# Second sweep of the GNN kernel: the stored-weight group's query-key product and head factors kept in PSUM instead of SBUF

A Trainium2 kernel in raw Bass, reviewed for correctness before it was run.

## The reference

~~~python
import numpy as np
import jax
import jax.numpy as jnp
def _softmax(x, axis=-1):
    return jax.nn.softmax(x, axis=axis)
def _gelu(x):
    return jax.nn.gelu(x, approximate=True)
def _silu(x):
    return jax.nn.silu(x)
def _sigmoid(x):
    return jax.nn.sigmoid(x)
def _layernorm(x, axis=-1, eps=1e-05):
    m = jnp.mean(x, axis=axis, keepdims=True)
    v = jnp.var(x, axis=axis, keepdims=True)
    return (x - m) / jnp.sqrt(v + eps)
def _scatter_add(tgt, idx, src, axis=0):
    return tgt.at[idx].add(src)
def _segment_sum(src, seg, n):
    return jax.ops.segment_sum(src, seg, n)
kernel_name = 'mk_gnn_resnorm_d2_gnn_r32_9cefbe'
def setup_inputs(seed: int=0):
    np.random.seed(seed)
    _w = jnp.asarray
    def _rec_inputs():
        import jax
        import jax.numpy as jnp
        _gk = jax.random.key(seed)
        x = -0.0003713 + 1 * jax.random.normal(jax.random.fold_in(_gk, 1), (3125, 128), jnp.float32)
        _s = jax.random.randint(jax.random.fold_in(_gk, 2), (50000,), 0, 3125, jnp.int32)
        _d = jax.random.randint(jax.random.fold_in(_gk, 3), (50000,), 0, 3125, jnp.int32)
        _loop = jnp.arange(3125, dtype=jnp.int32)
        src = jnp.concatenate([_s, _d, _loop])
        dst = jnp.concatenate([_d, _s, _loop])
        _o = jnp.argsort(dst, stable=True)
        src = src[_o]
        dst = dst[_o]
        edge_attr_32 = 0.000189758 + 1.00013 * jax.random.normal(jax.random.fold_in(_gk, 12), (103125, 32), jnp.float32)
        edge_attr_64 = -8.16379e-05 + 0.999858 * jax.random.normal(jax.random.fold_in(_gk, 13), (103125, 64), jnp.float32)
        edge_weight = jax.random.uniform(jax.random.fold_in(_gk, 15), (103125,), jnp.float32, 0.0, 1)
        return (x, src, dst, edge_attr_32, edge_attr_64, edge_weight)
    x, src, dst, edge_attr_32, edge_attr_64, edge_weight = _rec_inputs()
    def _L0_gnn_setup():
        import jax, jax.numpy as jnp
        import numpy as np
        N_NODES = 3125
        N_EDGES = 50000
        D_IN = 128
        D_OUT = 128
        key = jax.random.key(seed)
        k1, k2, k3 = jax.random.split(key, 3)
        x = jax.random.normal(k1, (N_NODES, D_IN), dtype=jnp.float32)
        edge_index = jax.random.randint(k2, (2, N_EDGES), 0, N_NODES, dtype=jnp.int64)
        limit = float(np.sqrt(6.0 / (D_IN + D_OUT)))
        weight = jax.random.uniform(k3, (D_IN, D_OUT), dtype=jnp.float32, minval=-limit, maxval=limit)
        bias = jnp.zeros((D_OUT,), dtype=jnp.float32)
        return {'x': x, 'edge_index': edge_index, 'weight': weight, 'bias': bias}
    _L0_gnn_all = _L0_gnn_setup()
    _L0_gnn_in = {k: v for k, v in _L0_gnn_all.items() if k in ('weight', 'bias')}
    del _L0_gnn_all
    def _L1_gnn_setup():
        import jax, jax.numpy as jnp
        import numpy as np
        N_NODES = 3125
        N_EDGES = 50000
        D = 128
        H = 8
        HD = D // H
        RAD_IN, SPH_IN, HID = (64, 32, 256)
        AVG_NUM_NEIGHBORS = 16.0
        def _mlp(x, w0, b0, w1, b1):
            return jax.nn.silu(x @ w0 + b0) @ w1 + b1
        key = jax.random.key(seed)
        ks = jax.random.split(key, 16)
        def glorot(k, shape):
            fan_in, fan_out = (shape[0], shape[1])
            s = jnp.sqrt(2.0 / (fan_in + fan_out))
            return jax.random.normal(k, shape, dtype=jnp.float32) * s
        return {'node_feats': jax.random.normal(ks[0], (N_NODES, D), dtype=jnp.float32), 'edge_feats': jax.random.normal(ks[1], (N_EDGES, RAD_IN), dtype=jnp.float32), 'chi_scalar': jax.random.normal(ks[2], (N_EDGES, SPH_IN), dtype=jnp.float32), 'cutoffs': jax.random.uniform(ks[3], (N_EDGES,), dtype=jnp.float32), 'senders': jax.random.randint(ks[4], (N_EDGES,), 0, N_NODES, dtype=jnp.int32), 'receivers': jax.random.randint(ks[5], (N_EDGES,), 0, N_NODES, dtype=jnp.int32), 'rad_w0': glorot(ks[6], (RAD_IN, HID)), 'rad_b0': jnp.zeros((HID,), jnp.float32), 'rad_w1': glorot(ks[7], (HID, D)), 'rad_b1': jnp.zeros((D,), jnp.float32), 'sph_w0': glorot(ks[8], (SPH_IN, HID)), 'sph_b0': jnp.zeros((HID,), jnp.float32), 'sph_w1': glorot(ks[9], (HID, D)), 'sph_b1': jnp.zeros((D,), jnp.float32), 'wq': glorot(ks[10], (D, D)), 'wk': glorot(ks[11], (D, D)), 'wv': glorot(ks[12], (D, D))}
    _L1_gnn_all = _L1_gnn_setup()
    _L1_gnn_in = {k: v for k, v in _L1_gnn_all.items() if k in ('rad_w0', 'rad_b0', 'rad_w1', 'rad_b1', 'sph_w0', 'sph_b0', 'sph_w1', 'sph_b1', 'wq', 'wk', 'wv')}
    del _L1_gnn_all
    return {'x': x, 'src': src, 'dst': dst, 'edge_attr_32': edge_attr_32, 'edge_attr_64': edge_attr_64, 'edge_weight': edge_weight, 'L0_gnn_weight': _L0_gnn_in['weight'], 'L0_gnn_bias': _L0_gnn_in['bias'], 'L1_gnn_rad_w0': _L1_gnn_in['rad_w0'], 'L1_gnn_rad_b0': _L1_gnn_in['rad_b0'], 'L1_gnn_rad_w1': _L1_gnn_in['rad_w1'], 'L1_gnn_rad_b1': _L1_gnn_in['rad_b1'], 'L1_gnn_sph_w0': _L1_gnn_in['sph_w0'], 'L1_gnn_sph_b0': _L1_gnn_in['sph_b0'], 'L1_gnn_sph_w1': _L1_gnn_in['sph_w1'], 'L1_gnn_sph_b1': _L1_gnn_in['sph_b1'], 'L1_gnn_wq': _L1_gnn_in['wq'], 'L1_gnn_wk': _L1_gnn_in['wk'], 'L1_gnn_wv': _L1_gnn_in['wv']}
def reference(x, src, dst, edge_attr_32, edge_attr_64, edge_weight, L0_gnn_weight, L0_gnn_bias, L1_gnn_rad_w0, L1_gnn_rad_b0, L1_gnn_rad_w1, L1_gnn_rad_b1, L1_gnn_sph_w0, L1_gnn_sph_b0, L1_gnn_sph_w1, L1_gnn_sph_b1, L1_gnn_wq, L1_gnn_wk, L1_gnn_wv):
    import jax
    import jax.numpy as jnp
    def _L0_gnn_ref(x, edge_index, weight, bias):
        import jax, jax.numpy as jnp
        import numpy as np
        N_NODES = 3125
        N_EDGES = 50000
        D_IN = 128
        D_OUT = 128
        num_nodes = x.shape[0]
        src = edge_index[0]
        dst = edge_index[1]
        deg = jax.ops.segment_sum(jnp.ones_like(src, dtype=x.dtype), src, num_segments=num_nodes)
        deg_safe = jnp.where(deg > 0, deg, jnp.ones_like(deg))
        deg_inv_sqrt = jnp.where(deg > 0, jax.lax.rsqrt(deg_safe), jnp.zeros_like(deg))
        norm = deg_inv_sqrt[src] * deg_inv_sqrt[dst]
        h = x @ weight
        msgs = norm[:, None] * h[src]
        out = jax.ops.segment_sum(msgs, dst, num_segments=num_nodes)
        return out + bias
    def _L1_gnn_ref(node_feats, edge_feats, chi_scalar, cutoffs, senders, receivers, rad_w0, rad_b0, rad_w1, rad_b1, sph_w0, sph_b0, sph_w1, sph_b1, wq, wk, wv):
        import jax, jax.numpy as jnp
        import numpy as np
        N_NODES = 3125
        N_EDGES = 50000
        D = 128
        H = 8
        HD = D // H
        RAD_IN, SPH_IN, HID = (64, 32, 256)
        AVG_NUM_NEIGHBORS = 16.0
        def _mlp(x, w0, b0, w1, b1):
            return jax.nn.silu(x @ w0 + b0) @ w1 + b1
        n_nodes = node_feats.shape[0]
        w_ij = _mlp(edge_feats, rad_w0, rad_b0, rad_w1, rad_b1)
        w_ij = w_ij + _mlp(chi_scalar, sph_w0, sph_b0, sph_w1, sph_b1)
        w_ij = w_ij.reshape(-1, H, HD)
        q = (node_feats @ wq).reshape(-1, H, HD)[receivers]
        k = (node_feats @ wk).reshape(-1, H, HD)[senders]
        alpha = (q * w_ij * k).sum(axis=-1) / jnp.sqrt(jnp.float32(HD))
        alpha = alpha * cutoffs[:, None]
        v = (node_feats @ wv).reshape(-1, H, HD)[senders]
        out = jax.ops.segment_sum(alpha[..., None] * v, receivers, num_segments=n_nodes) / AVG_NUM_NEIGHBORS
        return out.reshape(n_nodes, D)
    edge_index = jnp.stack([src, dst])
    x = _layernorm(x + _L0_gnn_ref(x, edge_index, L0_gnn_weight, L0_gnn_bias), axis=-1)
    x = _layernorm(x + _L1_gnn_ref(x, edge_attr_64, edge_attr_32, edge_weight, src, dst, L1_gnn_rad_w0, L1_gnn_rad_b0, L1_gnn_rad_w1, L1_gnn_rad_b1, L1_gnn_sph_w0, L1_gnn_sph_b0, L1_gnn_sph_w1, L1_gnn_sph_b1, L1_gnn_wq, L1_gnn_wk, L1_gnn_wv), axis=-1)
    return x
_drawn_inputs = setup_inputs
def setup_inputs(seed=0):
    import zlib
    import numpy as np
    out = dict(_drawn_inputs(seed))
    spreads = {'L0_gnn_bias': (0.0, 0.1),
     'L1_gnn_rad_b0': (0.0, 0.553),
     'L1_gnn_rad_b1': (0.0, 0.358),
     'L1_gnn_sph_b0': (0.0, 0.582),
     'L1_gnn_sph_b1': (0.0, 0.339)}
    factors = {}
    for name, (base, spread) in spreads.items():
        noise = np.random.default_rng([zlib.crc32(name.encode()), seed]).standard_normal(out[name].shape)
        drawn = base * np.exp(spread * noise) if base else spread * noise
        out[name] = jnp.asarray(drawn.astype(out[name].dtype))
    for name, factor in factors.items():
        out[name] = (out[name] * factor).astype(out[name].dtype)
    return out
~~~

## The kernel before

This version passed the check below.

Parts that the change does not touch are left out, as marked.

~~~python
from contextlib import ExitStack
import concourse.bass as bass
from concourse import mybir
P = 128
WIN = 42
PARTS = 3
DIGITS = 64
TILES = 4
GE = P * TILES
HEADS, HD = 8, 16
RAD, SPH, HID = 64, 32, 256
EPS = 1e-5
AVG_NEIGHBORS = 16.0
UNROLL = 4
FIRST, LAST = 3, 2
UNROLL1, LAST1 = 8, 8
UNROLL2, LAST2 = 4, 4
CHUNK = 4
LO = P
NARROW = 12
KEY0 = 128
WIDE = 112
SPANS = 3
SPAN_BATCHES = 12
CLOSE = 8
GATHERED = 7
HOTS = 6
# ... lines 28 to 32 left out
ALU = mybir.AluOpType
ACT = mybir.ActivationFunctionType
AX = mybir.AxisListType
# ... lines 36 to 83 left out
def at(eng, value):
    return value if isinstance(value, int) else eng.snap(value)
def ds(start, size):
    return bass.DynSlice(start, size)
def build(nc, x, x_pad, src_idx, src_e, dst_e, dst_row, dst_first, cut_e, rad_t, sph_t, w_l0, b_l0, rad_w0, rad_b0,
          rad_w1, rad_b1, sph_w0, sph_b0, sph_w1, sph_b1, wq, wk, wv, out):
    N, D = x.shape
    NB = x_pad.shape[1]
    NP = NB * P
    G = dst_row.shape[0]
    COLS = G * TILES
    WINDOWS1, WINDOWS2 = -(-NP // NARROW), -(-NP // WIN)
    QROWS = PARTS * WIN
    PAIRS = G // 2
    UNITS = (PAIRS + 1) // 2
    COLS1 = UNITS * GATHERED + 1
    DENSE = COLS - COLS1
    COUNTED = DENSE // 2
    assert DENSE % 2 == 0 and COUNTED == 9 * (UNITS - 1) // 2
    KEYS = NB * NARROW
    LEN = 2 * SPAN_BATCHES
    PRODUCTS = -(-COUNTED // (SPANS * SPAN_BATCHES))
    assert UNROLL1 == CLOSE and 2 * SPANS * SPAN_BATCHES == 9 * CLOSE and PRODUCTS == (UNITS - 2) // CLOSE + 1
    MLPS2 = G - UNITS
    DEG_COLS = 18
    DEG_STEPS = -(-COLS // DEG_COLS)
    assert (DEG_STEPS - FIRST - LAST) % UNROLL == 0
    CHUNKS = -(-NB // CHUNK)
    XS_DVE = 0, NB * 3 // 10, NB * 6 // 10
    XS_ACT = NB * 6 // 10, NB * 8 // 10, NB
    HI = NP // DIGITS
    with ExitStack() as ctx:
        def sb(name, shape, dt=F32):
            return ctx.enter_context(nc.sbuf_tensor(name, shape, dt))
        def shared(name, shape, dt):
            with nc.sbuf_tensor(name, shape, dt) as tile:
                return tile
        def sem(name):
            return ctx.enter_context(nc.semaphore(name))
        def sems(name, k):
            return [sem(f"{name}{i}") for i in range(k)]
        relrow_d = nc.dram_tensor("relrow_d", (G, GE), BF16).ap()
        xs_d = nc.dram_tensor("xs_d", (NP, D), F32).ap()
        kv_d = nc.dram_tensor("kv_d", (NP, 2 * D), F32).ap()
        w_d = nc.dram_tensor("w_d", (PAIRS * P, TILES * D), F32).ap()
        q_d = nc.dram_tensor("q_d", (NP + WIN, PARTS, D), BF16).ap()
        acc = sb("acc", [P, NP + WIDE])
        nodes = sb("nodes", [P, NB, D])
        rounded = shared("rounded", [P, RING2 * TILES * 2 * D], F32R)
        arena = sb("arena", [P, RING2 * TILES * 2 * D])
        spare = shared("spare", [P, SPANS * NB * WIDE], F32)
        count = sb("count", [P, SPANS * NB * WIDE], F32R)
        xs_hi = shared("xs_hi", [P, NB, D], F32R)
        late = sb("late", [P, 3 * 2 * GE + GE + 64])
        idx = sb("idx", [P, 4, 2 * TILES], I32)
        onehot = sb("onehot", [P, 2, 2 * TILES + 2, WIN])
        qwin = sb("qwin", [P, 2, D], BF16)
        xraw = sb("xraw", [RAD, 3, 2, GE])
        xsplit = sb("xsplit", [P, 2, 2, GE], F32R)
        hid = sb("hid", [P, 2, 4, GE])
        w_sb = sb("w_sb", [P, 2, TILES * D])
        red = sb("red", [P, 2, TILES, HEADS])
        alpha = sb("alpha", [P, TILES, HEADS])
        rel0 = sb("rel0", [P, COLS])
        rel1 = sb("rel1", [P, COLS1])
        rel = sb("rel", [P, COLS])
        cut = sb("cut", [P, COLS])
        relrow0 = sb("relrow0", [PAIRS, 2, GE])
        relrow = sb("relrow", [PAIRS, 2, GE], BF16)
        base_f = sb("base_f", [P, PAIRS])
        base_i = sb("base_i", [1, PAIRS], I32)
        base1_f = sb("base1_f", [P, UNITS])
        base1_i = sb("base1_i", [1, UNITS], I32)
        off = sb("off", [P, 1])
        passes_i = sb("passes_i", [1, 2], I32)
        spread = sb("spread", [P, 8])
        tile_f = sb("tile_f", [P, DENSE])
        coff = sb("coff", [P, DENSE])
        coff_i = sb("coff_i", [1, DENSE // 2], I32)
        span_f = sb("span_f", [1, PRODUCTS * SPANS])
        span_i = sb("span_i", [1, PRODUCTS * SPANS], I32)
        near = sb("near", [P, DENSE])
        hi8 = sb("hi8", [P, DENSE])
        key = sb("key", [P, DENSE])
        low_f = sb("low_f", [P, DENSE])
        iota_key = sb("iota_key", [P, KEYS], BF16)
        low_hot = sb("low_hot", [P, 2 * HOTS, LO], BF16)
        key_hot = sb("key_hot", [P, 2 * HOTS, KEYS], BF16)
        iota_win = sb("iota_win", [P, WIN])
        iota_part = sb("iota_part", [P, 1])
        iota_row = sb("iota_row", [1, WIN, PARTS])
        ident = sb("ident", [P, P])
        ones = sb("ones", [P, P])
# ... lines 177 to 200 left out
        def part_i(tile, at, n):
            return tile[:, at:at + n].bitcast(I32), at + n
        prod, to = part(late, 0, 2 * TILES * D)
        prod = prod.rearrange("p (k f) -> p k f", k=2)
        msg, to = part(late, to, 2 * TILES * D)
        msg = msg.rearrange("p (k t f) -> p k t f", k=2, t=TILES)
        relrow_sb, to = part_bf(late, to, 4 * GE)
        relrow_sb = relrow_sb.rearrange("p (k e) -> p k e", k=4)
        onehot_t, to = part_bf(late, to, 2 * GE)
        onehot_t = onehot_t.rearrange("p (k e) -> p k e", k=2)
        dst_ei, to = part_i(late, 0, COLS)
        half_i, to = part_i(late, to, 2 * DENSE)
        half_i = half_i.rearrange("p (k e) -> p k e", k=2)
        tile_i, to = part_i(late, to, COLS)
        dst_rowi, to = part_i(late, to, 2 * GE)
        dst_rowi = dst_rowi[0:PAIRS, :].rearrange("p (k e) -> p k e", k=2)
        base_bi, to = part_i(late, to, PAIRS)
        gath1, to = part(arena, 0, 4 * TILES * D)
        gath1 = gath1.rearrange("p (k f) -> p k f", k=4)
        xs_sb, to = part(arena, to, NB * D)
        xs_sb = xs_sb.rearrange("p (b f) -> p b f", b=NB)
        check, to = part(arena, to, COLS + 2 * DENSE)
        src_i, to = part_i(arena, to, COLS)
        dig_i, _ = part_i(arena, 0, 2 * COLS)
        dig_i = dig_i.rearrange("p (k e) -> p k e", k=2)
        hi_hot, to = part_bf(arena, 0, 4 * HI * DEG_COLS)
        hi_hot = hi_hot.rearrange("p (k t a) -> p k t a", k=4, t=DEG_COLS)
        lo_hot, to = part_bf(arena, 4 * TILES * D, 4 * DIGITS * DEG_COLS)
        lo_hot = lo_hot.rearrange("p (k t a) -> p k t a", k=4, t=DEG_COLS)
        digits = hid[:, :, :, :].rearrange("p a b c -> p (a b c)")
        dig, to = part_bf(digits, 0, 4 * DEG_STEPS * DEG_COLS)
        dig = dig.rearrange("p (j c k) -> p j c k", j=2, k=2)
        gath2 = arena[:, :].rearrange("p (k f) -> p k f", k=RING2)
        counts = count[:, :].rearrange("p (k h w) -> p k h w", k=SPANS, h=NB)
        q_rest = prod
        q_parts, to = part_bf(spare, 0, 4 * 3 * CHUNK * D)
        xs_lo = rounded[:, 4 * TILES * D:4 * TILES * D + NB * D].rearrange("p (b f) -> p b f", b=NB)
        q_parts = q_parts.rearrange("p (k t f) -> p k t f", k=4, t=3)
        kv_out = arena[:, 0:4 * CHUNK * 2 * D].rearrange("p (c b f) -> p c b f", c=4, b=CHUNK)
        def blocks(c):
            return range(CHUNK * c, min(NB, CHUNK * (c + 1)))
        bank = [ctx.enter_context(nc.psum_tensor(f"bank{i}", [P, 512], F32)) for i in range(8)]
        hid1_ps, hid2_ps = bank[0:4], bank[0:3]
        w1_ps, w2_ps = bank[4:5], bank[3:5]
        count_ps = bank[5:7]
        sum1_ps = bank[7][:, 0:WIN]
        span_ps = bank[7][:, 3 * WIN:3 * WIN + SPANS * WIDE]
        q_ps = bank[5:7]
        sum2_ps = bank[7][:, 0:WIN]
        s_dst = sem("s_dst")
        s_dig = sem("s_dig")
        s_src = sem("s_src")
        s_wts = sem("s_wts")
        s_const = sem("s_const")
        s_part = sem("s_part")
        s_whi = sem("s_whi")
        s_cast = sem("s_cast")
        s_table = sem("s_table")
        s_split = sem("s_split")
        s_biased = sem("s_biased")
        s_pre = sem("s_pre")
        s_set = sem("s_set")
        s_viol = sem("s_viol")
        s_hot = sem("s_hot")
        s_degmm = sem("s_degmm")
        s_degp = sem("s_degp")
        s_xsa = sem("s_xsa")
        s_xs = sem("s_xs")
        s_bias = sem("s_bias")
        s_biasc = sem("s_biasc")
        s_pass1 = sem("s_pass1")
        s_fill = sem("s_fill")
        s_batch = sem("s_batch")
        s_count = sem("s_count")
# ... lines 275 to 319 left out
        s_q = sem("s_q")
        s_qk = sem("s_qk")
        s_qkw = sem("s_qkw")
        s_red = sem("s_red")
        s_al = sem("s_al")
# ... lines 325 to 336 left out
        WEIGHTS = 16 * 19
# ... lines 338 to 346 left out
        def tiles1(s):
            return GATHERED + (1 if s.is_last() else 0)
        def gathered1(s, j):
            return (s.turn(2) + 1) * 16 * (TILES - j) + (16 if j and s.is_last() else 0)
        def batches(s):
            if s.is_last():
# ... lines 353 to 370 left out
        def _(sp):
# ... lines 372 to 382 left out
            for j, b in enumerate((rad_b0, sph_b0)):
                sp.dma_start(b0[:, 2 * j:2 * j + 2], b.rearrange("(c p) -> p c", p=P),
                              allow_slow_non_contiguous=True).then_inc(s_wts, 16)
            for j, w in enumerate((rad_w1, sph_w1)):
                sp.dma_start(w1[:, 2 * j:2 * j + 2, :], w.rearrange("(c p) f -> p c f", p=P)).then_inc(s_wts, 16)
# ... lines 388 to 410 left out
            def store_weights(s):
                row = at(sp, s.n * P)
                sp.wait_ge(s_wcopy, s.tick + 1)
                sp.dma_start(w_d[ds(row, P), :],
                             w_sb[:, s.slot(2), :]).then_inc(s_wstore[s.slot(2)], 16)
            def load_idx1(s):
                first, n = at(sp, s.n * GATHERED), tiles1(s)
# ... lines 418 to 469 left out
            def load_weights(s):
                row = at(sp, s.n * P)
                if not s.before(2):
                    sp.wait_ge(s_qkw, (s - 2).sub(4, 0, G).tick + 1)
                sp.dma_start(w_sb[:, s.slot(2), :], w_d[ds(row, P), :]).then_inc(s_wload[s.slot(2)], 16)
            def first_loads(p):
                sp.wait_ge(s_rows, p + 1)
# ... lines 477 to 492 left out
            for c in range(CHUNKS):
                n, rows = len(blocks(c)), slice(blocks(c)[0] * P, (blocks(c)[-1] + 1) * P)
                sp.wait_ge(s_lo, c + 1)
                for part in range(PARTS):
# ... lines 497 to 499 left out
                    if c == 1:
                        sp.dma_start(q_d[NP:NP + WIN, part, :],
                                     q_parts[0:WIN, 1, part, 0:D]).then_inc(s_qt[1], 16)
            def sweep2(s):
                mlps, first = mlps2(s), s.sub(4, 0, G)
# ... lines 505 to 525 left out
            def next_loads(p):
# ... lines 527 to 534 left out
                sp.dma_start(relrow_d.rearrange("(p j) e -> p j e", j=2), relrow[:, :, :]).then_inc(s_relrow, 16)
                sp.wait_ge(s_qkw, p * G + G)
                sp.sem_inc(s_sp_pass, 1)
                load_weights(s)
# ... lines 539 to 558 left out
            if N % P:
                sp.dma_start(out[N // P * P:N, :], nodes[0:N % P, N // P, :]).then_inc(s_out, 16)
            sp.wait_ge(s_out, 16 * (-(-(N // P) // CHUNK) + (1 if N % P else 0)))
        @block.gpsimd
        def _(pool):
            pool.iota(check[:, 0:KEYS], [[1, KEYS]], base=-KEY0, channel_multiplier=0,
                      allow_small_or_imprecise_dtypes=True).then_inc(s_const, 1)
            pool.wait_ge(s_const, 1)
            pool.tensor_copy(iota_key[:, :], check[:, 0:KEYS]).then_inc(s_const, 1)
            pool.memset(dig[:, :, COLS:DEG_STEPS * DEG_COLS, :], 255.0).then_inc(s_const, 1)
            pool.iota(iota_win[:, :], [[1, WIN]], base=0, channel_multiplier=0,
                      allow_small_or_imprecise_dtypes=True).then_inc(s_const, 1)
            pool.iota(iota_row[:, :, :], [[PARTS, WIN], [0, PARTS]], base=0, channel_multiplier=0,
                      allow_small_or_imprecise_dtypes=True).then_inc(s_const, 1)
            pool.memset(ones[:, :], 1.0).then_inc(s_const, 1)
            pool.memset(onehot[:, :, :, :], 0.0).then_inc(s_fill, 1)
# ... lines 575 to 678 left out
        def _(act):
# ... lines 680 to 721 left out
            act.wait_ge(s_bias, 1)
            act.activation(b1_full[:, :], bank[4][:, 0:D], ACT.Copy).then_inc(s_biasc, 1)
            act.wait_ge(s_biasc, 1)
            def seed_bias(w_ps, mlp):
# ... lines 726 to 750 left out
            def sweep1(s):
# ... lines 752 to 755 left out
                if not s.before(2):
                    act.wait_ge(s_wstore[s.slot(2)], ((s - 2).round(2) + 1) * 16)
                act.activation(w_sb[:, s.slot(2), :], w1_ps[0][:, :], ACT.Copy).then_inc(s_wcopy, 1)
                if not s.is_last():
                    act.wait_ge(s_wcopy, s.tick + 1)
# ... lines 761 to 779 left out
            def copy_transposes(c):
                act.wait_ge(s_tr, c + 1)
                cols = slice(0, len(blocks(c)) * P)
                own = slice(blocks(c)[0] * P, (blocks(c)[-1] + 1) * P)
                act.activation(acc[:, own], bank[2 + c % 2][:, cols], ACT.Copy).then_inc(s_trc, 1)
            def q_hi(c):
                cols = slice(0, len(blocks(c)) * D)
                act.wait_ge(s_projq, c + 1)
                if c >= 4:
                    act.wait_ge(s_qt[c % 4], 48 * (c // 4) + (48 if c % 4 == 1 else 0))
                act.activation(q_parts[:, c % 4, 0, cols], bank[4 + c % 2][:, cols], ACT.Copy).then_inc(s_hi, 1)
            def q_mid(c):
                cols = slice(0, len(blocks(c)) * D)
                act.wait_ge(s_rest, c + 1)
                act.activation(q_parts[:, c % 4, 1, cols], q_rest[:, c % 2, cols], ACT.Copy).then_inc(s_mid, 1)
            def copy_kv(c):
                if c >= 4:
                    act.wait_ge(s_kvt[c % 4], c // 4 * 16)
                for b in blocks(c)[::2]:
                    n = min(2, NB - b)
                    act.wait_ge(s_proj, b + n)
                    act.activation(kv_out[:, c % 4, b % CHUNK:b % CHUNK + n, :].rearrange("p b f -> p (b f)"),
                                   bank[6 + b // 2 % 2][:, 0:n * 2 * D], ACT.Copy).then_inc(s_projc, 1)
            def layer0_row(b):
                return nodes[:, b, :]
# ... lines 805 to 842 left out
        def _(pe):
# ... lines 844 to 856 left out
            pe.wait_ge(s_const, 8)
            pe.matmul(bank[4][:, :], ones[0:2, :], b1_wide, start=True, stop=True).then_inc(s_bias, 1)
            pe.wait_ge(s_pre, PRE.viol)
            pe.matmul(bank[0][:, 0:1], ones[:, :], small[:, 2:3], start=True, stop=True).then_inc(s_viol, 1)
            pe.wait_ge(s_pre, PRE.passes)
            n_pass1, n_pass2 = passes(pe, 1), passes(pe, 2)
# ... lines 863 to 880 left out
            def layer2(s, mlp, w_ps, chunks=range(4)):
# ... lines 882 to 889 left out
                for c in chunks:
                    pe.wait_ge(mlp.s_silu, s.tick * 4 + c + 1)
                    for t in range(TILES):
                        mm = pe.matmul(w_ps[:, t * D:(t + 1) * D], hid[:, b, c, t * P:(t + 1) * P], w1[:, c, :],
                                       start=False, stop=(c == 3), skip_group_check=True)
                if 3 in chunks:
                    mm.then_inc(mlp.s_w, 1)
            def add_tile(rows, b, k, n):
                return pe.matmul(bank[7][:, 0:3 * WIN], rows, onehot[:, b, k:k + 3, :].rearrange("p t n -> p (t n)"),
                                 start=(k == 0), stop=(k == n - 1), skip_group_check=True)
            def sum1(s):
                b = s.slot(2)
# ... lines 902 to 922 left out
            def sum_spans(added):
                pe.wait_ge(s_add, added)
                for h in range(NB):
                    for xs in (xs_hi, xs_lo):
                        mm = pe.matmul(span_ps, xs[:, h, :], counts[:, :, h, :], start=(h == 0 and xs is xs_hi),
                                       stop=(h == NB - 1 and xs is xs_lo), skip_group_check=True)
                mm.then_inc(s_span, 1)
            def sweep1(s):
# ... lines 931 to 933 left out
                if s.is_last():
                    pe.wait_ge(s_acc1, s.tick)
                    sum_spans((s.p + 1) * COUNTED)
                else:
                    count_batch(own[0])
                    layer1(s + 1, mlp1)
# ... lines 940 to 956 left out
            def convolve(c):
                if c >= 2:
                    pe.wait_ge(s_row, blocks(c - 2)[-1] + 1)
                for b in blocks(c):
                    at = b % CHUNK * D
                    mm = pe.matmul(bank[c % 2][:, at:at + D], acc[:, b * P:(b + 1) * P], w_l0_sb[:, :],
                                   start=True, stop=True, skip_group_check=True)
                mm.then_inc(s_conv, 1)
            def transpose(c):
                if c >= 2:
                    pe.wait_ge(s_trc, c - 1)
                for b in blocks(c):
                    pe.wait_ge(s_norm, b + 1)
                    at = b % CHUNK * P
                    mm = pe.transpose(bank[2 + c % 2][:, at:at + P], nodes[:, b, :], ident[:, :])
                mm.then_inc(s_tr, 1)
            def project_kv(c):
                pe.wait_ge(s_trc, c + 1)
                for b in blocks(c):
                    if b >= 4 and b % 2 == 0:
                        pe.wait_ge(s_projc, b // 2 - 1)
                    to = b % 2 * 2 * D
                    pe.matmul(bank[6 + b // 2 % 2][:, to:to + 2 * D], acc[:, b * P:(b + 1) * P], wqkv[:, D:3 * D],
                              start=True, stop=True, skip_group_check=True).then_inc(s_proj, 1)
            def project_q(c):
                if c >= 2:
                    pe.wait_ge(s_rest, c - 1)
                for b in blocks(c):
                    at = b % CHUNK * P
                    mm = pe.matmul(bank[4 + c % 2][:, at:at + D], acc[:, b * P:(b + 1) * P], wqkv[:, 0:D],
                                   start=True, stop=True, skip_group_check=True)
                mm.then_inc(s_projq, 1)
            convolve(0)
            convolve(1)
            for c in range(CHUNKS):
                if c + 2 < CHUNKS:
                    convolve(c + 2)
                transpose(c)
                if c >= 1:
                    project_kv(c - 1)
            project_kv(CHUNKS - 1)
            for c in range(CHUNKS):
                project_q(c)
            pe.wait_ge(s_projc, (NB + 1) // 2)
            pe.wait_ge(s_rest, CHUNKS)
            def expand_q(g):
                pair, j = Step(g.c // 2, max(1, g.unroll // 2), g.i, g.p, PAIRS), g.slot(2)
                pe.wait_ge(s_hott, g.tick + 1)
                if j == 0:
                    pe.wait_ge(s_qw[pair.slot(2)], (pair.round(2) + 1) * 16)
                if not g.before(2):
                    pe.wait_ge(s_qk, (g - 2).tick + 1)
                for t in range(TILES):
                    to, edges = q_ps[j][:, t * D:(t + 1) * D], slice(t * P, (t + 1) * P)
                    mm = pe.matmul(to, onehot_t[0:QROWS, j, edges], qwin[0:QROWS, pair.slot(2), :], start=True, stop=True,
                                   skip_group_check=True)
                mm.then_inc(s_q, 1)
            def sum2(g, turn=None):
                pair, j = Step(g.c // 2, max(1, g.unroll // 2), g.i, g.p, PAIRS), g.slot(2)
                pe.wait_ge(s_msg, (turn or g).tick + 1)
                if j == 0 and not pair.before(1):
                    pe.wait_ge(s_acc2, pair.tick)
                for t in range(TILES):
                    mm = add_tile(msg[:, j, t, :], pair.slot(2), j * TILES + t, 2 * TILES)
                mm.then_inc(s_sum2, 1)
            def mlp_group(m, group):
                if not m.is_last():
                    layer1(m + 1, mlp2, range(3))
                w_ps = w2_ps[m.slot(2)]
                if not m.before(2):
                    pe.wait_ge(s_msg, (group - (2 if m.slot(3) == 2 else 3)).tick + 1)
                layer2(m, mlp2, w_ps, range(1))
                if not m.is_last():
                    layer1(m + 1, mlp2, range(3, 4))
                layer2(m, mlp2, w_ps, range(1, 4))
            def sweep2(s):
# ... lines 1033 to 1064 left out
            for c in range(CHUNKS):
                for b in blocks(c):
                    at = b % CHUNK * P
                    mm = pe.transpose(bank[c][:, at:at + P], acc[:, b * P:(b + 1) * P], ident[:, :])
                mm.then_inc(s_ftr, 1)
        @block.vector
        def _(dve):
# ... lines 1072 to 1104 left out
            for own, half in ((deg, 0), (deg_odd, DIGITS)):
                by_half = bank[1][half:half + DIGITS, 0:HI].rearrange("p (b h) -> p h b", h=2)
                pre(dve.tensor_copy(own[0:DIGITS, :], by_half[:, 0, :]))
                v = pre(dve.tensor_copy(own[DIGITS:P, :], by_half[:, 1, :]))
# ... lines 1109 to 1116 left out
            v = pre(dve.scalar_tensor_tensor(out=dinv[:, :], in0=deg[:, :], scalar=0.5, in1=dinv[:, :],
                                             op0=ALU.is_gt, op1=ALU.mult))
            assert v == PRE.dinv, v
            dve.wait_ge(s_wts, WEIGHTS)
# ... lines 1121 to 1177 left out
            def start_pass1(p):
# ... lines 1179 to 1183 left out
                dve.wait_ge(s_pass1, p * PASS1 + 4)
                dve.tensor_scalar(check[:, own], rel[:, own], small[:, 5:6], 1024.0, ALU.is_ge, ALU.mult).then_inc(s_pass1, 1)
                dve.tensor_scalar(check[:, COLS:COLS + DENSE], key[:, :], float(NARROW - KEY0), 1024.0, ALU.is_ge, ALU.mult).then_inc(s_pass1, 1)
                dve.tensor_scalar(check[:, COLS + DENSE:COLS + 2 * DENSE], key[:, :], float(-KEY0), -1024.0, ALU.is_lt,
                                  ALU.mult).then_inc(s_pass1, 1)
                dve.tensor_scalar(off[:, :], off[:, :], float(NARROW), None, ALU.add).then_inc(s_pass1, 1)
                dve.tensor_tensor(key[:, :], key[:, :], hi8[:, :], ALU.add).then_inc(s_pass1, 1)
# ... lines 1191 to 1196 left out
            def next_rows():
                dve.tensor_scalar(relrow[:, :, :], relrow0[:, :, :], off[0:PAIRS, 0:1], float(PARTS),
                                  ALU.subtract, ALU.mult).then_inc(s_rows, 1)
            def start_pass2(p):
                dve.tensor_scalar(base_i[:, :], base_f[0:1, :], off[0:1, 0:1], None, ALU.add).then_inc(s_pass2, 1)
                dve.tensor_scalar(rel[:, :], rel0[:, :], off[:, 0:1], None, ALU.subtract).then_inc(s_pass2, 1)
                dve.wait_ge(s_pass2, p * PASS2 + 2)
                dve.tensor_scalar(off[:, :], off[:, :], float(WIN), None, ALU.add).then_inc(s_pass2, 1)
                dve.wait_ge(s_pass2, p * PASS2 + PASS2)
            def one_hot(s, first=2 * TILES, n=2 * TILES):
# ... lines 1207 to 1247 left out
            def sweep1(s):
# ... lines 1249 to 1261 left out
                if product(s):
# ... lines 1263 to 1273 left out
                    batch(1)
                else:
                    batch(0)
                    batch(1)
# ... lines 1278 to 1286 left out
                if product(s):
                    dve.wait_ge(s_wide, (product(s).tick + 1) * SPANS)
                add_window(bases[0], WIN, sum1_ps, s_sum1, s.tick + 1, s_acc1, s.tick)
                for j in range(3, len(own)):
                    batch(j)
# ... lines 1292 to 1303 left out
            v_off = pre(dve.memset(off[:, :], 0.0))
            v = pre(dve.tensor_scalar(base_f[:, :], base_f[:, :], small[:, 3:4], None, ALU.mult))
            v_rb = pre(dve.tensor_scalar(small[0:PAIRS, 4:5], relrow0[:, 0, 0:1], small[0:PAIRS, 3:4], None, ALU.mult))
            pre_wait(v)
            pre(dve.tensor_tensor(by_pair(rel0[:, :]), by_pair(dst_f[:, :]), pair_bcast(base_f[:, :]), ALU.subtract))
# ... lines 1309 to 1331 left out
            def layer0_row(b):
# ... lines 1333 to 1335 left out
                at = b % CHUNK * D
                dve.scalar_tensor_tensor(out=nodes[:, b, :], in0=bank[b // CHUNK % 2][:, at:at + D],
                                         scalar=dinv[:, b:b + 1], in1=nodes[:, b, :],
                                         op0=ALU.mult, op1=ALU.add).then_inc(s_row, 1)
                return nodes[:, b, :]
            def scale_and_shift(c, s_std, s_inv, s_shift):
# ... lines 1342 to 1344 left out
                dve.scalar_tensor_tensor(out=shift[:, own], in0=meanvar[:, own, 0], scalar=-1.0, in1=rstd[:, own],
                                         op0=ALU.mult, op1=ALU.mult).then_inc(s_shift, 1)
            def rest_of_q(c):
                cols = slice(0, len(blocks(c)) * D)
                dve.wait_ge(s_hi, c + 1)
                if c >= 2:
                    dve.wait_ge(s_lo, c - 1)
                dve.tensor_tensor(q_rest[:, c % 2, cols], bank[4 + c % 2][:, cols], q_parts[:, c % 4, 0, cols],
                                  ALU.subtract).then_inc(s_rest, 1)
            def low_of_q(c):
# ... lines 1355 to 1361 left out
            scale_and_shift(0, s_std, s_inv, s_shift)
            for c in range(CHUNKS + 1):
                if c + 1 < CHUNKS:
                    scale_and_shift(c + 1, s_std, s_inv, s_shift)
                if c + 2 < CHUNKS:
                    statistics(c + 2, layer0_row, s_row, lambda b: b + 1, s_bn, s_mv)
                    variance(c + 2, s_mv, s_var)
            for c in range(CHUNKS + 1):
                if c < CHUNKS:
                    rest_of_q(c)
                if c >= 1:
                    low_of_q(c - 1)
            def pair_of(g):
                return Step(g.c // 2, max(1, g.unroll // 2), g.i, g.p, PAIRS)
            def kv(g):
                return gath2[:, g.slot(RING2), :].rearrange("p (t c f) -> p t c f", t=TILES, c=2)
            def one_hot_t(g):
                pair, j = pair_of(g), g.slot(2)
                if j == 0:
                    dve.wait_ge(s_rr[pair.slot(2)], (pair.round(2) + 1) * 16)
                if not g.before(2):
                    dve.wait_ge(s_q, (g - 2).tick + 1)
                dve.tensor_scalar(onehot_t[0:QROWS, j, :], relrow_sb[0:QROWS, 2 * pair.slot(2) + j, :], iota_part[0:QROWS, :], None,
                                  ALU.is_equal).then_inc(s_hott, 1)
            def times_k(g):
                j = g.slot(2)
                dve.wait_ge(s_gath2[g.slot(RING2)], (g.turn(RING2) + 1) * 16 * TILES)
                dve.wait_ge(s_q, g.tick + 1)
                if not g.before(2):
                    dve.wait_ge(s_red, (g - 2).tick + 1)
                dve.tensor_tensor(prod[:, j, :].rearrange("p (t f) -> p t f", t=TILES), kv(g)[:, :, 0, :],
                                  q_ps[j][:, :].rearrange("p (t f) -> p t f", t=TILES), ALU.mult).then_inc(s_qk, 1)
            def times_w(g, s=None, m=None):
                j = g.slot(2)
                dve.wait_ge(s_qk, g.tick + 1)
                if m is None:
                    dve.wait_ge(s_wload[s.slot(2)], (s.round(2) + 1) * 16)
                    w = w_sb[:, s.slot(2), :]
                else:
                    dve.wait_ge(mlp2.s_w, m.tick + 1)
                    w = w2_ps[m.slot(2)][:, :]
                dve.tensor_tensor(prod[:, j, :], prod[:, j, :], w, ALU.mult).then_inc(s_qkw, 1)
            def head_sums(g, turn=None):
                j = g.slot(2)
                dve.wait_ge(s_qkw, (turn or g).tick + 1)
                dve.tensor_reduce(red[:, j, :, :].rearrange("p t h -> p (t h)"),
                                  prod[:, j, :].rearrange("p (h d) -> p h d", d=HD), AX.X, ALU.add).then_inc(s_red, 1)
            def factors(m):
                if m is None:
                    return alpha[:, :, :]
                return w2_ps[m.slot(2)][:, 0:TILES * HEADS].rearrange("p (t h) -> p t h", t=TILES)
            def times_cutoff(g, m=None, turn=None):
                j = g.slot(2)
                weight = cut[:, ds(g.n * TILES, TILES)].unsqueeze(2).to_broadcast([P, TILES, HEADS])
                dve.wait_ge(s_red, (turn or g).tick + 1)
                dve.tensor_tensor(factors(m), red[:, j, :, :], weight, ALU.mult).then_inc(s_al, 1)
            def message(g, m=None, turn=None):
                j = g.slot(2)
                a = factors(m).unsqueeze(3).to_broadcast([P, TILES, HEADS, HD])
                dve.wait_ge(s_al, (turn or g).tick + 1)
                if not g.before(2):
                    dve.wait_ge(s_sum2, (g - 2).tick + 1)
                dve.tensor_tensor(msg[:, j, :, :].rearrange("p t (h d) -> p t h d", d=HD),
                                  kv(g)[:, :, 1, :].rearrange("p t (h d) -> p t h d", d=HD), a,
                                  ALU.mult).then_inc(s_msg, 1)
            def add_pair(pair, base):
                if not pair.before(1):
                    dve.wait_ge(s_acc2, pair.tick)
                add_window(base, WIN, sum2_ps, s_sum2, pair.tick * 2 + 2, s_acc2, pair.tick)
            def last_step2(s):
                g, m, pairs = s.sub(4, 0, G), mlps2(s), pairs2(s)
                bases = load(base_i, s.n * 2 - 1, 2, NP - 1)
                times_w(g, s=s)
                head_sums(g, turn=g - 1)
                times_cutoff(g, turn=g - 1)
                message(g, turn=g - 1)
                dve.wait_ge(s_relrow, s.p * 16 + 16)
                next_rows()
                times_w(g - 1, m=m[0] - 1)
                head_sums(g - 1, turn=g)
                times_cutoff(g - 1, m[0] - 1, turn=g)
                message(g - 1, m[0] - 1, turn=g)
                times_k(g + 1)
                times_w(g + 1, m=m[0])
                head_sums(g + 1)
                times_cutoff(g + 1, m[0])
                message(g + 1, m[0])
                add_pair(pairs[0] - 1, bases[0])
                add_pair(pairs[0], bases[1])
            def sweep2(s):
                g, m, pairs = s.sub(4, 0, G), mlps2(s), pairs2(s)
                if s.is_last():
                    last_step2(s)
                    return
                if s.before(1):
                    split_lo(m[0], mlp2)
                    one_hot(pairs[0])
                    one_hot_t(g)
                    one_hot_t(g + 1)
                    times_k(g)
                    split_lo(m[1], mlp2)
                    one_hot_t(g + 2)
                    bases = load(base_i, 0, 1, NP - 1)
                else:
                    bases = load(base_i, s.n * 2 - 1, 2, NP - 1)
                    times_w(g - 1, m=m[0] - 1)
                times_w(g, s=s)
                if not s.before(1):
                    head_sums(g - 1)
                split_lo(m[2], mlp2)
                if not s.before(1):
                    times_cutoff(g - 1, m[0] - 1)
                times_k(g + 1)
                if not s.before(1):
                    message(g - 1, m[0] - 1)
                head_sums(g)
                one_hot_t(g + 3)
                times_cutoff(g)
                message(g)
                times_w(g + 1, m=m[0])
                times_k(g + 2)
                head_sums(g + 1)
                if not s.before(1):
                    add_pair(pairs[0] - 1, bases[0])
                times_cutoff(g + 1, m[0])
                one_hot(pairs[1])
                message(g + 1, m[0])
                split_lo(m[2] + 1, mlp2)
                one_hot_t(g + 4)
                times_w(g + 2, m=m[1])
                times_k(g + 3)
                head_sums(g + 2)
                add_pair(pairs[0], bases[-1])
                times_cutoff(g + 2, m[1])
                one_hot_t(g + 5)
                message(g + 2, m[1])
                if not s.is_last(2):
                    split_lo(m[2] + 2, mlp2)
                    one_hot_t(g + 6)
                one_hot(pairs[1] + 1)
                times_k(g + 4)
            n_pass2 = passes(dve, 2)
            dve.wait_ge(s_trc, CHUNKS)
            dve.wait_ge(s_part, 16)
            with dve.Fori(0, n_pass2) as p:
                start_pass2(p)
                steps2(dve, sweep2, p)
                dve.wait_ge(s_acc2, p * PAIRS + PAIRS)
                dve.wait_ge(s_again[1], p + 1)
            def layer1_row(b):
                return bank[b // CHUNK][:, b % CHUNK * P:(b % CHUNK + 1) * P]
            for c in range(CHUNKS):
                statistics(c, layer1_row, s_ftr, lambda b: b // CHUNK + 1, s_fbn, s_fmv)
                variance(c, s_fmv, s_fvar)
                if c >= 1:
                    scale_and_shift(c - 1, s_fstd, s_finv, s_fshift)
            scale_and_shift(CHUNKS - 1, s_fstd, s_finv, s_fshift)
PASS1 = 12
PASS2 = 3
class PRE:
    digits = 1
    deg = 9
    dinv = 11
    xs = 12
    viol = 19
# ... lines 1527 to 1544 left out
def kernel(**inputs):
# ... lines 1546 to 1571 left out
    for m in ("rad", "sph"):
        for w in ("w0", "b0", "w1", "b1"):
            arrays[f"{m}_{w}"] = a[f"L1_gnn_{m}_{w}"]
    nc = bacc.Bacc("TRN2", target_bir_lowering=False, num_devices=1)
    args = {k: nc.dram_tensor(f"in_{k}", v.shape, mybir.dt.from_np(v.dtype), kind="ExternalInput").ap()
            for k, v in arrays.items()}
    args["out"] = nc.dram_tensor("out_0", a["x"].shape, F32, kind="ExternalOutput").ap()
# ... lines 1579 to 1582 left out
~~~

## The change

In the second sweep, every fourth group takes its edge weights from `w_sb` in SBUF, so `times_w` and `message` for that group each read two SBUF tensors and contend with GpSimd for the shared port. The change has `times_k(..., stored=True)` write its product back over the queries in `q_ps[j]`, and `times_w` then reads that PSUM bank beside `w_sb`. The head factors move from the SBUF tile `alpha` to spare columns of PSUM bank 7, so `message` reads one operand from each memory. `expand_q` waits on `s_qkw` instead of `s_qk` before it refills a query bank that holds such a product.

~~~diff
--- before.py
+++ after.py
@@ -142,9 +142,8 @@
         xsplit = sb("xsplit", [P, 2, 2, GE], F32R)
         hid = sb("hid", [P, 2, 4, GE])
         w_sb = sb("w_sb", [P, 2, TILES * D])
         red = sb("red", [P, 2, TILES, HEADS])
-        alpha = sb("alpha", [P, TILES, HEADS])
         rel0 = sb("rel0", [P, COLS])
         rel1 = sb("rel1", [P, COLS1])
         rel = sb("rel", [P, COLS])
         cut = sb("cut", [P, COLS])
@@ -246,8 +245,9 @@
         sum1_ps = bank[7][:, 0:WIN]
         span_ps = bank[7][:, 3 * WIN:3 * WIN + SPANS * WIDE]
         q_ps = bank[5:7]
         sum2_ps = bank[7][:, 0:WIN]
+        alpha_ps = bank[7][:, 4 * WIN:4 * WIN + TILES * HEADS].rearrange("p (t h) -> p t h", t=TILES)
         s_dst = sem("s_dst")
         s_dig = sem("s_dig")
         s_src = sem("s_src")
         s_wts = sem("s_wts")
@@ -1004,9 +1004,9 @@
                 pe.wait_ge(s_hott, g.tick + 1)
                 if j == 0:
                     pe.wait_ge(s_qw[pair.slot(2)], (pair.round(2) + 1) * 16)
                 if not g.before(2):
-                    pe.wait_ge(s_qk, (g - 2).tick + 1)
+                    pe.wait_ge(s_qkw if g.slot(4) == 2 else s_qk, (g - 2).tick + 1)
                 for t in range(TILES):
                     to, edges = q_ps[j][:, t * D:(t + 1) * D], slice(t * P, (t + 1) * P)
                     mm = pe.matmul(to, onehot_t[0:QROWS, j, edges], qwin[0:QROWS, pair.slot(2), :], start=True, stop=True,
                                    skip_group_check=True)
@@ -1382,34 +1382,34 @@
                 if not g.before(2):
                     dve.wait_ge(s_q, (g - 2).tick + 1)
                 dve.tensor_scalar(onehot_t[0:QROWS, j, :], relrow_sb[0:QROWS, 2 * pair.slot(2) + j, :], iota_part[0:QROWS, :], None,
                                   ALU.is_equal).then_inc(s_hott, 1)
-            def times_k(g):
+            def times_k(g, stored=False):
                 j = g.slot(2)
                 dve.wait_ge(s_gath2[g.slot(RING2)], (g.turn(RING2) + 1) * 16 * TILES)
                 dve.wait_ge(s_q, g.tick + 1)
                 if not g.before(2):
                     dve.wait_ge(s_red, (g - 2).tick + 1)
-                dve.tensor_tensor(prod[:, j, :].rearrange("p (t f) -> p t f", t=TILES), kv(g)[:, :, 0, :],
-                                  q_ps[j][:, :].rearrange("p (t f) -> p t f", t=TILES), ALU.mult).then_inc(s_qk, 1)
+                queries = q_ps[j][:, :].rearrange("p (t f) -> p t f", t=TILES)
+                to = queries if stored else prod[:, j, :].rearrange("p (t f) -> p t f", t=TILES)
+                dve.tensor_tensor(to, kv(g)[:, :, 0, :], queries, ALU.mult).then_inc(s_qk, 1)
             def times_w(g, s=None, m=None):
                 j = g.slot(2)
                 dve.wait_ge(s_qk, g.tick + 1)
                 if m is None:
                     dve.wait_ge(s_wload[s.slot(2)], (s.round(2) + 1) * 16)
-                    w = w_sb[:, s.slot(2), :]
+                    dve.tensor_tensor(prod[:, j, :], q_ps[j][:, :], w_sb[:, s.slot(2), :], ALU.mult).then_inc(s_qkw, 1)
                 else:
                     dve.wait_ge(mlp2.s_w, m.tick + 1)
-                    w = w2_ps[m.slot(2)][:, :]
-                dve.tensor_tensor(prod[:, j, :], prod[:, j, :], w, ALU.mult).then_inc(s_qkw, 1)
+                    dve.tensor_tensor(prod[:, j, :], prod[:, j, :], w2_ps[m.slot(2)][:, :], ALU.mult).then_inc(s_qkw, 1)
             def head_sums(g, turn=None):
                 j = g.slot(2)
                 dve.wait_ge(s_qkw, (turn or g).tick + 1)
                 dve.tensor_reduce(red[:, j, :, :].rearrange("p t h -> p (t h)"),
                                   prod[:, j, :].rearrange("p (h d) -> p h d", d=HD), AX.X, ALU.add).then_inc(s_red, 1)
             def factors(m):
                 if m is None:
-                    return alpha[:, :, :]
+                    return alpha_ps
                 return w2_ps[m.slot(2)][:, 0:TILES * HEADS].rearrange("p (t h) -> p t h", t=TILES)
             def times_cutoff(g, m=None, turn=None):
                 j = g.slot(2)
                 weight = cut[:, ds(g.n * TILES, TILES)].unsqueeze(2).to_broadcast([P, TILES, HEADS])
@@ -1457,9 +1457,9 @@
                     split_lo(m[0], mlp2)
                     one_hot(pairs[0])
                     one_hot_t(g)
                     one_hot_t(g + 1)
-                    times_k(g)
+                    times_k(g, stored=True)
                     split_lo(m[1], mlp2)
                     one_hot_t(g + 2)
                     bases = load(base_i, 0, 1, NP - 1)
                 else:
@@ -1498,9 +1498,9 @@
                 if not s.is_last(2):
                     split_lo(m[2] + 2, mlp2)
                     one_hot_t(g + 6)
                 one_hot(pairs[1] + 1)
-                times_k(g + 4)
+                times_k(g + 4, stored=True)
             n_pass2 = passes(dve, 2)
             dve.wait_ge(s_trc, CHUNKS)
             dve.wait_ge(s_part, 16)
             with dve.Fori(0, n_pass2) as p:
~~~

## The check

The check is the build for the chip, then a run in the instruction-level simulator with its race detector on. The run must end, and the outputs must be finite and agree with the reference within bounds. The ways it can end:

A. it passes
B. a data race: two accesses to the same memory (SBUF, PSUM or DRAM) that nothing orders, a PSUM bank conflict among them
C. a semaphore race: a wait that different increments can meet, or an increment or clear that is not ordered with a wait and can change what the wait sees
D. deadlock or hang: instructions wait on each other for ever, whether the build finds the cycle, the simulator stops, or the run times out
E. NaN or inf turns up in an output or on the way
F. wrong values: finite, but they differ from the reference by more than the check allows
G. a read of memory that was never written or still holds another tile's data, or an access out of bounds
H. the build refuses the kernel: no space, an operand or instruction that the hardware rules do not allow, or a check of the builder such as low-precision accumulation
I. the chip stops the program with an error

## The review, before the run

Let g be the first group of a step, a multiple of 4. Step s handles g-1, g, g+1 and g+2, and only g uses `w_sb`.

**q_ps as a product buffer.**
- `times_k(g, stored=True)` writes `q_ps[0]` in place, and `times_w(g)` reads it after `s_qk >= g+1`.
- The next writer of that bank is `expand_q(g+2)`. Its `g.slot(4)` is 2, so it waits for `s_qkw >= g+1`.
- `times_w` runs in the order g-1, g, g+1, g+2, so that count means `times_w(g)` is done.
- The last step swaps g and g-1, but no `expand_q(g+2)` exists there.
- `expand_q(g+1)` uses the other bank.
- Every stored group is covered: group 0 in the first step, and `times_k(g + 4, stored=True)` for the rest, including the last step's g.
- Across passes, SP waits for `s_qkw` at `p * G + G` before the next loads.

**prod.** `times_w(g)` is now the first writer of `prod[0]` for g. `times_k(g)` has already waited for `s_red` of g-2, so the old contents have been read.

**Deadlock from the later wait.** `times_w(g)` sits behind `times_w(g-1)`, which needs the previous step's last MLP. That MLP's `layer2` is released by `message(g-3)`, long before `expand_q(g+2)` can run. A cycle would need PE to place `expand_q(g+2)` ahead of that MLP. PE's `sweep2` is not shown, but that order is unlikely.

**Operand rules.** Each changed DVE instruction has at most one PSUM tensor input. All PSUM writes are fp32. Columns 168 to 199 fit the bank and lie clear of `add_tile`'s columns 0 to 125. `span_ps` overlaps them but belongs to pass 1. A `start=True` matmul clears bits, not data, so the factors survive. The numerics are unchanged.

**Bank 7, the least trusted place.** `alpha_ps = bank[7][:, 4 * WIN:...]` shares its bank with `sum2_ps`. PE writes that bank on all partitions in `sum2`, through `add_tile` into `bank[7][:, 0:3 * WIN]`. The Trainium skill's PSUM page says two engines on one bank and quadrant collide even at disjoint columns. The columns being separate therefore does not help.

DVE's order in a middle step is `times_k(g+1)`, `message(g-1)`, `head_sums(g)`, `one_hot_t(g+3)`, `times_cutoff(g)` (writes bank 7), `message(g)` (reads bank 7). `message(g-1)` raises `s_msg` to g, which releases `sum2(g-1)` on PE.

No DVE wait holds `times_cutoff(g)` until `sum2(g-1)` ends:
- `head_sums(g)` and `times_cutoff(g)` wait only on DVE's own counts.
- `one_hot_t(g+3)` waits for `expand_q(g+1)`, which `times_k(g+1)` already needed before `message(g-1)`.
- `message(g)` waits for `s_sum2 >= g-1`, which covers `sum2(g-2)`. It comes after the write of `alpha_ps`, and it still leaves out `sum2(g-1)`.

With g = 4, `sum2(3)` starts at `s_msg >= 4`, while `message(4)` needs only `s_sum2 >= 3`.

The other direction would need `sum2(g-1)` to wait for `message(g)`. Its wait is `s_msg >= g`. The MLP waits use `s_msg` of g-2, g-1 and g+1. `expand_q(g+4)` in front of it would deadlock, because `message(g+1)` waits for `sum2(g-1)`. A `turn` argument in the unshown PE step could order it, but that serves the last step's swapped messages.

In the last step, `times_cutoff(g)` can likewise meet `sum2(g-2)`, since the matching wait stands only in the later `message(g)`.

The old `alpha` in SBUF had no such neighbour. Elsewhere the kernel guards this bank: PE takes `pe.wait_ge(s_acc1, s.tick)` before `sum_spans`, although `span_ps` and `sum1_ps` are disjoint columns. The change adds no comparable wait.

Chances: A 15%, B 74%, C 1%, D 5%, E 0.5%, F 2%, G 0.5%, H 1.5%, I 0.5%.

Forecast: B

## The result

The version failed with a data race.

~~~text
PsumBankConflict: PSUM bank conflict (core 0): DVE WRITE(bank7) and the earlier PE WRITE(bank7) both use PSUM bank 7, partitions 0-31, and nothing orders them: the earlier instruction is PE instruction #3333 and engine DVE is only synchronized with PE instructions through #3299. Two engines may not access one 2048-byte PSUM bank within the same 32-partition quadrant at the same time, reads included and whether or not their bytes overlap (here partitions 0-127 on PE and 0-127 on DVE): the bank is one single-ported RAM per partition and the hardware does not arbitrate. On trn2 the NEFF runs to completion and NRT reports TRAINIUM_NC_ERROR_TYPE_PSUM_COLLISION (NRT_EXEC_COMPLETED_WITH_ERR, code 1004), a colliding read can return corrupted data and a colliding Activation or DVE write is mostly dropped; measured for every pairing of a PE write, an Activation read or write and a DVE read or write in one block, clean across quadrants and across banks. Order the two with a semaphore wait, or put them on different banks. (neuron-cc's scheduler fences such pairs, in a pass concourse does not run; Tile serializes the accesses to each PSUM bank.)
Prior Instruction I-8344 :  PE Matmult out=[dt.float32@bank7_set:[[512, 128], [1, 126]]] in=[dt.float32@onehot_set+714:[[840, 128], [1, 126]], dt.float32@late_set+1920:[[3648, 128], [1, 128]]] start_tensor_calc=False stop_tensor_calc=True tile_size=(128, 128) tile_position=(0, 0)  update:S[s_sum2]++1
Current Instruction I-14087 : DVE TensorTensor wait:S[s_red]>=R[DVE_tmp_14036] out=[dt.float32@bank7_set+168:[[512, 128], [1, 32]]] in=[dt.float32@red_set:[[64, 128], [1, 32]], dt.float32@cut_set+16:[[808, 128], [1, 4], [0, 8]]] op=AluOpType.mult  update:S[s_al]++1
~~~

## The repair

A later version passed the same check. Against the failing version:

~~~diff
--- before.py
+++ after.py
@@ -240,19 +240,19 @@
             return range(CHUNK * c, min(NB, CHUNK * (c + 1)))
         bank = [ctx.enter_context(nc.psum_tensor(f"bank{i}", [P, 512], F32)) for i in range(8)]
         hid1_ps, hid2_ps = bank[0:4], bank[0:3]
         w1_ps, w2_ps = bank[4:5], bank[3:5]
         count_ps = bank[5:7]
         sum1_ps = bank[7][:, 0:WIN]
         span_ps = bank[7][:, 3 * WIN:3 * WIN + SPANS * WIDE]
         q_ps = bank[5:7]
         sum2_ps = bank[7][:, 0:WIN]
-        alpha_ps = bank[7][:, 4 * WIN:4 * WIN + TILES * HEADS].rearrange("p (t h) -> p t h", t=TILES)
+        alpha_ps = q_ps[0][:, 0:TILES * HEADS].rearrange("p (t h) -> p t h", t=TILES)
         s_dst = sem("s_dst")
         s_dig = sem("s_dig")
         s_src = sem("s_src")
         s_wts = sem("s_wts")
         s_const = sem("s_const")
         s_part = sem("s_part")
         s_whi = sem("s_whi")
         s_cast = sem("s_cast")
         s_table = sem("s_table")
@@ -999,19 +999,19 @@
                 project_q(c)
             pe.wait_ge(s_projc, (NB + 1) // 2)
             pe.wait_ge(s_rest, CHUNKS)
             def expand_q(g):
                 pair, j = Step(g.c // 2, max(1, g.unroll // 2), g.i, g.p, PAIRS), g.slot(2)
                 pe.wait_ge(s_hott, g.tick + 1)
                 if j == 0:
                     pe.wait_ge(s_qw[pair.slot(2)], (pair.round(2) + 1) * 16)
                 if not g.before(2):
-                    pe.wait_ge(s_qkw if g.slot(4) == 2 else s_qk, (g - 2).tick + 1)
+                    pe.wait_ge(s_msg if g.slot(4) == 2 else s_qk, (g - 2).tick + 1)
                 for t in range(TILES):
                     to, edges = q_ps[j][:, t * D:(t + 1) * D], slice(t * P, (t + 1) * P)
                     mm = pe.matmul(to, onehot_t[0:QROWS, j, edges], qwin[0:QROWS, pair.slot(2), :], start=True, stop=True,
                                    skip_group_check=True)
                 mm.then_inc(s_q, 1)
             def sum2(g, turn=None):
                 pair, j = Step(g.c // 2, max(1, g.unroll // 2), g.i, g.p, PAIRS), g.slot(2)
                 pe.wait_ge(s_msg, (turn or g).tick + 1)
                 if j == 0 and not pair.before(1):
~~~

## Which parts matter

Each of these was run through the same check:

- only the part of the repair at lines 249 to 249 (from `alpha_ps = bank[7][:, 4 * WIN:4 * WIN + TILES * HEADS].rearrange("p (t`) of the failing version: failed with a data race ("PsumBankConflict: PSUM bank conflict (core 0): PE WRITE(bank5) and the earlier DVE READ(bank5) both use PSUM bank 5, partitions 0-31, and nothing orders them: the earlier instruction is DVE instruction #1742 and engine PE is only synchronized with DVE instructions through #1733. Two engines may not access one 2048-byte PSUM bank within the same 32-partition quadrant at the same time, reads included and whether or not their bytes overlap (here partitions 0-127 on DVE and 0-127 on PE): the bank is one single-ported RAM per partition and the hardware does n")
- only the part of the repair at lines 1008 to 1008 (from `pe.wait_ge(s_qkw if g.slot(4) == 2 else s_qk, (g - 2).tick + 1)`) of the failing version: failed with a data race, as before

## Why

The fault is the new home of the head factors:

`alpha_ps = bank[7][:, 4 * WIN:4 * WIN + TILES * HEADS].rearrange("p (t h) -> p t h", t=TILES)`

Bank 7 is also where PE accumulates `sum2`, through `add_tile` into `bank[7][:, 0:3 * WIN]`. The columns are disjoint, 168 to 199 against 0 to 125. The checker demands an order between engines per bank and quadrant, and both instructions cover partitions 0-127.

The offsets in the message identify both instructions.
- **DVE:** it reads `cut_set+16`. `times_cutoff` reads `cut[:, ds(g.n * TILES, TILES)]`, and 16 / 4 gives group 4. It reads `red` at offset 0, which is slot 0. It writes `bank7_set+168`, which is `4 * WIN`.
- **PE:** it reads `onehot_set+714`. One pair slot is 10 * 42 = 420 columns, and 714 = 420 + 7 * 42, so this is pair slot 1, k = 7. In `late`, `msg` starts at 1024, and 1024 + 512 + 3 * 128 = 1920, so j = 1, t = 3. That is the last matmul of `sum2` for the odd group of a slot-1 pair, and it carries the `s_sum2` increment. The DVE order below makes it pair 1, group 3.

The order of events in a middle step, with g = 4:
1. `message(g - 1, m[0] - 1)` raises `s_msg`, which releases `sum2(3)` on PE.
2. DVE goes on with `head_sums(4)`, `one_hot_t(7)` and `times_cutoff(4)`.
3. `times_cutoff(4)` waits only for `s_red`, DVE's own count. `one_hot_t(7)` waits for `expand_q(5)`, which `times_k(5)` had already needed before `message(3)`.
4. So `times_cutoff(4)` may write bank 7 while `sum2(3)` writes it. Of PE's `sum2` calls, the later `message(4)` waits only as far as `sum2(2)`.

The tool says the same in its own numbers: PE instruction #3333, with DVE synchronized only through #3299.

The repair has two parts, and the partial runs show that both are needed.
- **Line 249** moves `alpha_ps` to `q_ps[0]`, bank 5, so the factors no longer share a bank with `sum2`. Alone it failed with another conflict: a PE write of bank 5 against an earlier DVE read. The old wait on `s_qkw` frees the bank once `times_w(g)` is done, yet `message(g)` reads the factors there later. That read is most likely the one named; the excerpt does not print the instruction.
- **Line 1008** makes `expand_q` wait for `s_msg` when `g.slot(4) == 2`, so for a stored group g, `expand_q(g+2)` refills bank 5 only after `message(g)`. Alone it failed with a data race, as before, with `alpha_ps` still in bank 7.

Together they order the accesses rather than quiet the checker. `times_k(g)` waits on `s_q` for `expand_q(g)`, and the next refill waits on `s_msg` for `message(g)`. Between the two the bank belongs to DVE. On DVE itself the factors overwrite product columns 0 to 31 only after `times_w(g)`, by the chain `s_qkw`, `head_sums`, `s_red`, `times_cutoff`.

The in-place product of `times_k(..., stored=True)` and the `times_w` that reads it were left as they were. In the printed code they are ordered, and the complete version with them passed.

## On a chip

The fault could do harm on a chip whenever the two instructions overlap: the Trainium skill's PSUM page reports that a PE write and a VectorE write on one bank and quadrant raise `PSUM_COLLISION` (status 1004), and that the VectorE write is mostly dropped, which here would lose head factors. For this pairing of writes at disjoint columns the page's measurement comes from one host only. How often the two would overlap on silicon is not run.

## The review in hindsight

The review was right, in both letter and place. The deciding step was to refuse disjoint columns as protection for `alpha_ps`, and then to list every wait between `message(g-1)` and `times_cutoff(g)` and show that none of them covers `sum2(g-1)`. Its example, g = 4 against `sum2(3)`, names the two groups that the tool's offsets decode to.

Its check of the other direction was brief but holds. `expand_q(g+4)` ahead of `sum2(g-1)` would indeed close a cycle: it needs `one_hot_t(g+4)`, which DVE issues after `message(g+1)`. The review left that link unstated. It also did not say that `expand_q(g+2)` and `expand_q(g+3)` in front of `sum2(g-1)` would not order the pair either, since the DVE counts they wait for are raised by instructions that DVE issues before `times_cutoff(g)` (the load behind the `s_qw` wait is not printed). Neither omission changes the conclusion.

It called the in-place product in `q_ps` safe for every group, and the repair kept that product.

## What to carry to other kernels

When a temporary moves from SBUF into spare columns of a PSUM bank, list every other engine that touches that bank and quadrant, and find a wait against each one, because disjoint columns do not help. Check the first write of the temporary as well as its reads: a wait that stands in the later reader does not protect the earlier writer. When the temporary moves into a bank that another engine refills, the refill has to wait for the temporary's last reader. Here the move and the wait each failed alone and passed together.
